# A change to a kernel

A Trainium2 kernel in raw Bass. Each change is traced through the code before it is run; then its result is given, and at the end why.

## The inputs

From the reference program:

~~~python
kernel_name = 'mk_lm_tower_d1_tok_ids512_r4_9d927a'
~~~

The reference program's inputs, by name, type and shape:

~~~text
x: int32 [2, 2048]
L0_tok_weight: float32 [64, 128]
L0_tok_end_ids: int32 [2]
L0_attn_Wq: float32 [8, 16]
L0_attn_Wk: float32 [8, 16]
L0_attn_Wv: float32 [8, 16, 16]
L0_attn_Wm: float32 [128, 128]
L0_ffn_ln_g: float32 [128]
L0_ffn_ln_b: float32 [128]
L0_ffn_w_r: float32 [8, 128]
L0_ffn_b_r: float32 [8]
L0_ffn_W1: float32 [8, 128, 512]
L0_ffn_b1: float32 [8, 512]
L0_ffn_W2: float32 [8, 512, 128]
L0_ffn_b2: float32 [8, 128]
~~~

## The kernel

This version passes the check below. Parts that the changes do not touch are left out, as marked.

~~~python
from contextlib import ExitStack
import numpy as np
import concourse.bass as bass
from concourse import mybir
F32 = mybir.dt.float32
F32R = mybir.dt.float32r
BF16 = mybir.dt.bfloat16
I32 = mybir.dt.int32
ALU = mybir.AluOpType
ACT = mybir.ActivationFunctionType
AX = mybir.AxisListType
P = 128
B, T, D = 2, 2048, 128
SYM = 64
STATES = 3
CLS = STATES * SYM
ROWS = B * CLS
NT = ROWS // P
H, HD = 8, 16
HA = HD + 1
VB = 2 * HA
LOW = 32
KR = LOW + B * H
Q_HI, Q_LO = 2 * LOW, 3 * LOW
E, DH = 8, 512
FT = DH // P
J = T // P
EPS = 1e-5
HALF = 64
PAIRS = H // 2
ABSENT = 1e18
BANK = 512
UNITS = NT * PAIRS
HT = 2 * B
def build(nc, x, weight, end_ids, columns, wv, wm, b_r, w1, ffn_columns, b2, w2, out):
    ctx = ExitStack()
    with ctx:
        def sb(name, shape, dt=F32):
            return ctx.enter_context(nc.sbuf_tensor(name, shape, dt))
        def sem(name):
            return ctx.enter_context(nc.semaphore(name))
        ps = ctx.enter_context(nc.psum_tensor("ps", [P, 8, BANK], F32))
# ... lines 43 to 50 left out
        br_row = sb("br_row", [P, E])
        ffn_cols = sb("ffn_cols", [P, E + E * FT])
        wr_t = ffn_cols[:, 0:E]
        b1_col = ffn_cols[:, E:].rearrange("p (e t) -> p e t", e=E)
        b2_rows = sb("b2_rows", [P, E, D])
        w1_f = sb("w1_f", [P, E, DH])
        w2_f = sb("w2_f", [P, E, FT, D])
        w1_hi = sb("w1_hi", [P, E, DH], F32R)
        w1_lo = sb("w1_lo", [P, E, DH], F32R)
# ... lines 60 to 62 left out
        half_of_row = sb("half_of_row", [P, 2])
        iota_part = sb("iota_part", [P, 1])
        iota_row = sb("iota_row", [P, SYM], BF16)
        iota_code = sb("iota_code", [P, STATES])
# ... lines 67 to 71 left out
        before = sb("before", [P, E, E])
        neg_half = sb("neg_half", [P, NT])
        warm = sb("warm", [P, 1])
        warm2 = sb("warm2", [P, 1])
        x_f = sb("x_f", [P, B, J])
        ends_f = sb("ends_f", [P, 2])
# ... lines 78 to 93 left out
        cls_dram = nc.dram_tensor("cls_dram", [1, B * J * P], BF16).ap()
# ... lines 95 to 144 left out
        gate = sb("gate", [P, NT, E])
        acc = sb("acc", [P, NT, D])
        tab = sb("tab", [P, NT, 2, D], F32R)
        hid = prob_flat[:, 0:2 * FT * ROWS].rearrange("p (k t r) -> p k t r", k=2, t=FT)
        y = w1_f[:].rearrange("p e (j d) -> p (e j) d", d=D).rearrange("p (b j) d -> p b j d", b=B)
        x_in = sem("x_in")
# ... lines 151 to 171 left out
        var3_ready = sem("var3_ready")
        rstd3_ready = sem("rstd3_ready")
        xn_ready = sem("xn_ready")
        xf_ready = sem("xf_ready")
# ... lines 176 to 227 left out
        hnt_ready = sem("hnt_ready")
        hn_split = sem("hn_split")
        logit_done = sem("logit_done")
        logit_read = sem("logit_read")
        gap_ready = sem("gap_ready")
        tanh_ready = sem("tanh_ready")
# ... lines 234 to 238 left out
        acc_step = sem("acc_step")
# ... lines 240 to 248 left out
        dve_step = sem("dve_step")
        BK_H0, BK_XNT, BK_QV, BK_CNT, BK_CHAIN = 4, 5, 6, 7, 3
        BK_QUERY, BK_KEY, BK_CLS = 4, 3, 2
        DIRECT_BANKS = (0, 1)
        TURNED_BANKS = (2, 4, 5)
        NEAR_BANKS = (3, 2, 1)
        O_BANKS = (7, 6)
        CHAIN_BANKS = (3, 0, 3)
        ROUTE_BANKS = (4, 5, 4)
        FIRST_BANKS = (1, 2, 6)
        FIRST_DOWN = (7, 5, 4)
        TILE_COLS = (slice(0, P), slice(P, 2 * P), slice(HALF, HALF + P))
        HOT_RUN = J // 2
        HOT_STEPS = HT * J // HOT_RUN
        Y_GROUPS = B * J // 2
        OUTPUTS = [(0, 1), (1, 1)] + [(g, 2) for g in range(2, Y_GROUPS - 2, 2)] + [(Y_GROUPS - 2, 1), (Y_GROUPS - 1, 1)]
        SMALL = 3
        def heads_parts(i):
            return (1, 3, 4)[i]
        def tile(i):
            return slice(i * P, (i + 1) * P)
        def att_bank(i):
            return CHAIN_BANKS[i]
        def down_bank(e, i):
            return FIRST_DOWN[i] if e == 0 else 4 + ((e - 1) * NT + i) % 4
        EARLY = E // 2
        def weigh_step(e, i):
            if e < EARLY:
                return NT + 3 * NT * e + i + 1
            return NT + 3 * NT * EARLY + NT * (e - EARLY) + i + 1
        def bias_step(e, i):
            return NT + 3 * NT * (e // 2) + NT + NT * (e % 2) + i + 1
        def direct_bank(n):
            return ps[:, DIRECT_BANKS[n % 2], 0:CLS * 2]
        def turned_bank(n):
            return ps[:, TURNED_BANKS[n % 3], 0:ROWS]
        block = ctx.enter_context(nc.Block())
        @block.sync
        def _(sp):
            sp.dma_start(x_i[:], x.rearrange("b (p j) -> p b j", p=P)).then_inc(x_in, 16)
            sp.dma_start(emb[:], weight).then_inc(emb_in, 16)
            sp.dma_start(wv_rows[:], wv).then_inc(wv_in, 16)
            for i in range(4):
                sp.dma_start(w1_f[:, 2 * i:2 * i + 2, :],
                             w1[2 * i:2 * i + 2].rearrange("e d f -> d e f")).then_inc(w1_in[i], 16)
            for i in range(4):
                for e in (2 * i, 2 * i + 1):
                    sp.dma_start(w2_f[:, e], w2[e].rearrange("(t f) d -> f t d", f=P)).then_inc(w2_in[i], 16)
            sp.dma_start(b2_rows[:].rearrange("p e d -> p (e d)"), b2.to_broadcast([P, E * D])).then_inc(b2_in, 16)
            sp.wait_ge(clsrow_ready, 1)
            sp.dma_start(cls_dram.rearrange("o (k p) -> (o k) p", p=P), cls_row[:]).then_inc(clsdram_out, 16)
            sp.wait_ge(clsdram_out, 16)
            sp.dma_start(cls_all[:].rearrange("p k t -> p (k t)"),
                         cls_dram.to_broadcast([P, B * J * P])).then_inc(clsall_in, 16)
            for n, (g, size) in enumerate(OUTPUTS):
                b, j = g * 2 // J, g * 2 % J
                sp.wait_ge(y_ready, g + size)
                sp.dma_start(out[b].rearrange("(p j) d -> p j d", j=J)[:, j:j + 2 * size, :],
                             y[:, b, j:j + 2 * size, :]).then_inc(y_out, 16)
            sp.wait_ge(y_out, 16 * len(OUTPUTS))
        @block.gpsimd
        def _(pool):
            n = 0
            def step(ins):
                nonlocal n
                n += 1
                ins.then_inc(pool_step, 1)
            def settle():
                pool.wait_ge(pool_step, n)
            G = nc.gpsimd
            step(G.memset(ident[:], 0.0))
# ... lines 320 to 323 left out
            G.affine_select(out=ident[:], in_=ident[:], compare_op=ALU.not_equal, fill=1.0,
                            base=0, pattern=[[-1, P]], channel_multiplier=1).then_inc(ident_ready, 1)
            G.iota(iota_part[:], pattern=[[0, 1]], base=0, channel_multiplier=1,
                   allow_small_or_imprecise_dtypes=True).then_inc(ident_ready, 1)
            G.iota(iota_row[:], pattern=[[1, SYM]], base=0, channel_multiplier=0,
# ... lines 329 to 353 left out
            for b in range(B):
                step(G.affine_select(out=state_absent[:], in_=state_absent[:], compare_op=ALU.not_equal,
                                     fill=ABSENT, base=-STATES * b, pattern=[[-1, STATES]],
                                     channel_multiplier=1))
                settle()
            G.affine_select(out=before[:], in_=before[:], compare_op=ALU.is_gt, fill=0.0, base=0,
                            pattern=[[1, E], [-1, E]], channel_multiplier=0).then_inc(select_ready, 1)
            step(G.memset(keys_hl[:].bitcast(F32), 0.0))
            settle()
            G.memset(keys_hl[Q_HI:Q_HI + H].bitcast(F32), -1.0).then_inc(key_zero, 1)
            G.memset(keys_hl[Q_LO:Q_LO + H].bitcast(F32), -1.0).then_inc(key_zero, 1)
            pool.wait_ge(key_zero, 2)
            pool.wait_ge(var_ready, 1)
            G.tensor_tensor(rstd[:, 1, 0:2], var[:, 1, 0:2], neg_half[:, 0:2], ALU.pow).then_inc(rstd_ready, 1)
            def low_w1(e):
                pool.wait_ge(w1_hi_ready, e)
                G.tensor_tensor(w1_lo[:, e], w1_f[:, e], w1_hi[:, e].bitcast(F32), ALU.subtract).then_inc(w1_lo_ready, 1)
            def root(i, k):
                pool.wait_ge(var3_ready, 2 * i + 2 - k)
                G.tensor_tensor(rstd3[:, i, k:k + 1], var3[:, i, k:k + 1], neg_half[:, 0:1],
                                ALU.pow).then_inc(rstd3_ready, 1)
            pool.wait_ge(var_ready, 2)
            G.tensor_tensor(rstd[:, 0], var[:, 0], neg_half[:], ALU.pow).then_inc(rstd_ready, 1)
            def weigh_counts():
                pool.wait_ge(values_copied, 2)
                pool.wait_ge(row_masks, 2)
                step(G.tensor_tensor(count_half[:], count[:].unsqueeze(2)
                                     .to_broadcast([P, B * STATES, 2]), half_of_row[:].unsqueeze(1)
                                     .to_broadcast([P, B * STATES, 2]), ALU.mult))
                settle()
                pool.wait_ge(value_zero, 1)
                for b in range(B):
                    G.tensor_copy(v_cnt[:, :, :, b * VB:(b + 1) * VB].rearrange("p s k (m e) -> p s k m e", m=2)[..., HD],
                                  count_half[:, b * STATES:(b + 1) * STATES].unsqueeze(2)
                                  .to_broadcast([P, STATES, PAIRS, 2])).then_inc(v_ready, 1)
            def weigh_values(b):
                heads_of = [P, PAIRS, 2, HD]
                for st in range(STATES):
                    G.tensor_tensor(v_cnt[:, st, :, b * VB:(b + 1) * VB].rearrange("p k (m e) -> p k m e", m=2)[..., 0:HD],
                                    v_rows[:, st * D:(st + 1) * D].rearrange("p (k m e) -> p k m e", k=PAIRS, m=2),
                                    count_half[:, b * STATES + st].unsqueeze(1).unsqueeze(3).to_broadcast(heads_of),
                                    ALU.mult).then_inc(v_ready, 1)
            weigh_counts()
            weigh_values(0)
            weigh_values(1)
            pool.wait_ge(base_coef, 1)
            for i in range(NT):
                G.tensor_scalar(u_h0[:, i], h0[:, i], base_scale[:, i:i + 1], base_shift[:, i:i + 1], ALU.mult,
                                ALU.add).then_inc(u_ready, 1)
            pool.wait_ge(side_ready, PAIRS - 1)
            pool.wait_ge(last_side, 2)
            for e in range(1, 6):
                low_w1(e)
            for k in (1, 0):
                for i in range(NT):
                    root(i, k)
            pool.wait_ge(hn_split, 2 * NT)
            for e in range(6, E):
                low_w1(e)
        @block.scalar
        def _(act):
            act.dma_start(ends_i[:], end_ids.to_broadcast([P, 2])).then_inc(end_in, 16)
            act.dma_start(cols[:], columns).then_inc(cols_in, 16)
            for dst, src in ((wm_sb[:], wm), (br_row[:], b_r.to_broadcast([P, E])), (ffn_cols[:], ffn_columns)):
                act.dma_start(dst, src).then_inc(small_in, 16)
            act.wait_ge(ident_ready, 2)
            nc.scalar.activation(warm[:], iota_part[:], ACT.Exp, scale=-1.0)
            act.wait_ge(query_zero, 1)
            act.wait_ge(row_masks, 1)
            nc.scalar.activation(query_side[0:KR].rearrange("p (b q) -> p b q", b=B),
                                 batch_of_row[0:KR].unsqueeze(2).to_broadcast([KR, B, CLS]), ACT.Copy).then_inc(batch_rows, 1)
            nc.scalar.activation(v_cnt[:, :, :, B * VB:P].rearrange("p s k n -> p (s k) n"),
                                 ident[:, 0:P - B * VB].unsqueeze(1).to_broadcast([P, STATES * PAIRS, P - B * VB]),
                                 ACT.Copy, scale=0.0).then_inc(value_zero, 1)
            for n, (a, z) in enumerate(((0, 2), (2, 3))):
                act.wait_ge(h0_done, n + 1)
                nc.scalar.activation(h0[:, a:z], ps[:, BK_H0, a * D:z * D].rearrange("p (t d) -> p t d", d=D),
                                     ACT.Copy).then_inc(h0_ready, 1)
            def high_w1(e):
                act.wait_ge(w1_in[e // 2], 16)
                nc.scalar.activation(w1_hi[:, e], w1_f[:, e], ACT.Copy).then_inc(w1_hi_ready, 1)
            def squares(n):
                k, st = n // STATES, n % STATES
                act.wait_ge(turned_done, n + 1)
                nc.scalar.activation(prob[:, k, st], turned_bank(n), ACT.Square, scale=0.5).then_inc(square_ready, 1)
            def spread_near(i):
                act.wait_ge(closest_ready, PAIRS * (i + 1))
                nc.scalar.activation(near[:, i], closest[:, i].unsqueeze(2).to_broadcast([P, H, SYM]), ACT.Square,
                                     scale=0.5).then_inc(near_ready, 1)
            def exps(i, k):
                act.wait_ge(shift_ready, i * PAIRS + k + 1)
                p = prob[:, k, :, tile(i)]
                nc.scalar.activation(p, p, ACT.Exp, scale=-1.0).then_inc(prob_ready, 1)
            def turn_heads(i):
                act.wait_ge(headst_done, i + 1)
                nc.scalar.activation(heads_t[:, i], ps[:, att_bank(i), 2 * P:3 * P], ACT.Copy).then_inc(headst_ready, 1)
            def take_residual(i):
                act.wait_ge(mean_read, i + 1)
                nc.scalar.activation(h1[:, i], ps[:, att_bank(i), 3 * P:4 * P], ACT.Copy).then_inc(h1_ready, 1)
            def take_rows(i):
                act.wait_ge(hnt_done, i + 1)
                nc.scalar.activation(hn_t[:, tile(i)], ps[:, ROUTE_BANKS[i], 0:P], ACT.Identity, scale=g_col,
                                     bias=b_col).then_inc(hnt_ready, 1)
            for e in range(1, 5):
                high_w1(e)
            act.wait_ge(xnt_ready, 1)
            nc.scalar.activation(xn_twice[:], ps[:, BK_XNT, 0:CLS].rearrange("p (s c) -> p s c", s=STATES).unsqueeze(2)
                                 .to_broadcast([P, STATES, 2, SYM]), ACT.Copy).then_inc(twice_ready, 1)
            high_w1(5)
            act.wait_ge(queryrow_done, 1)
            nc.scalar.activation(query_side[Q_HI:Q_LO + H].rearrange("p (b q) -> p b q", b=B),
                                 ps[Q_HI:Q_LO + H, BK_QUERY, 0:CLS].unsqueeze(1).to_broadcast([Q_LO + H - Q_HI, B, CLS]),
                                 ACT.Copy).then_inc(query_split, 1)
            high_w1(6)
            act.wait_ge(clsrow_done, 1)
            nc.scalar.activation(cls_row[:], ps[0:B * J, BK_CLS, 0:P], ACT.Copy).then_inc(clsrow_ready, 1)
            high_w1(7)
            def spread_keys(h):
                act.wait_ge(key_split, 2)
                nc.scalar.activation(key_side[:, :, h], keys_hl[:].bitcast(F32), ACT.Copy,
                                     scale=head_of_row[:, h:h + 1]).then_inc(last_side, 1)
            spread_keys(H - 2)
            spread_keys(H - 1)
            act.wait_ge(count_done, 1)
            nc.scalar.activation(count[:], ps[:, BK_CNT, 256:256 + B * STATES], ACT.Copy).then_inc(values_copied, 1)
            act.wait_ge(v_done, 1)
            nc.scalar.activation(v_rows[:], ps[:, BK_QV, 0:STATES * D], ACT.Copy).then_inc(values_copied, 1)
            act.wait_ge(cols_in, 16)
            for n in range(5):
                squares(n)
            spread_near(0)
            for n in range(5, 9):
                squares(n)
            spread_near(1)
            for n in range(9, 12):
                squares(n)
                exps(0, n - 9)
            exps(0, 3)
            spread_near(2)
            for k in range(PAIRS):
                exps(1, k)
            turn_heads(0)
            for k in range(PAIRS):
                exps(2, k)
            take_residual(0)
            act.wait_ge(small_in, 16 * SMALL)
            def first_gelu(i, f):
                act.wait_ge(first_done, i + 1)
                nc.scalar.activation(hid[:, 0, f, tile(i)], ps[:, FIRST_BANKS[i], f * P:(f + 1) * P], ACT.Gelu,
                                     bias=b1_col[:, 0, f:f + 1]).then_inc(first_ready, 1)
            turn_heads(1)
            turn_heads(2)
            take_residual(1)
            take_rows(0)
            nc.scalar.activation(warm2[:], iota_part[:], ACT.Gelu)
            take_residual(2)
            take_rows(1)
            first_gelu(0, 0)
            first_gelu(0, 1)
            first_gelu(0, 2)
            first_gelu(0, 3)
            take_rows(2)
            for f in range(FT):
                first_gelu(1, f)
            for f in range(FT):
                first_gelu(2, f)
            for e in range(1, E):
                for f in range(FT):
                    n = (e - 1) * FT + f
                    if n == 1:
                        act.wait_ge(gap_ready, 1)
                        nc.scalar.activation(pair_tanh[:], pair_gap[:], ACT.Tanh).then_inc(tanh_ready, 1)
                    act.wait_ge(up_done, n + 1)
                    if e >= 2:
                        act.wait_ge(down_done, NT * (e - 1))
                    nc.scalar.activation(hid[:, e % 2, f], ps[:, f, 0:ROWS], ACT.Gelu,
                                         bias=b1_col[:, e, f:f + 1]).then_inc(gelu_ready, 1)
            for g in range(Y_GROUPS):
                act.wait_ge(y_done, g + 1)
                nc.scalar.activation(y[:, g * 2 // J, g * 2 % J:g * 2 % J + 2],
                                     ps[:, g % 8, :].rearrange("p (j k d) -> p j k d", j=2, k=2)[:, :, 0],
                                     ACT.Copy).then_inc(y_hi, 1)
        @block.vector
        def _(dve):
            n = 0
            def step(ins):
                nonlocal n
                n += 1
                ins.then_inc(dve_step, 1)
            def settle():
                dve.wait_ge(dve_step, n)
            V = nc.vector
            step(V.memset(end_hot[:], 0.0))
            step(V.memset(carry_row[:, P:P + 1], 0.0))
            dve.wait_ge(ident_ready, 2)
            V.tensor_reduce(batch_of_row[:], ident[:].rearrange("p (j b h) -> p b j h", b=B, h=H), AX.XY,
                            ALU.add).then_inc(row_masks, 1)
            step(V.tensor_reduce(head_of_row[:], ident[:].rearrange("p (j h) -> p h j", h=H), AX.X, ALU.add))
            V.tensor_reduce(half_of_row[:], ident[:].rearrange("p (m c) -> p m c", m=2), AX.X, ALU.add).then_inc(row_masks, 1)
            dve.wait_ge(end_in, 16)
            step(V.tensor_copy(ends_f[:], ends_i[:]))
            dve.wait_ge(x_in, 16)
            V.tensor_copy(x_f[:], x_i[:]).then_inc(xf_ready, 1)
            settle()
            dve.wait_ge(xf_ready, 1)
            step(V.tensor_scalar(code0[:], x_f[:], ends_f[:, 0:1], 2.0, ALU.is_equal, ALU.mult))
            settle()
            step(V.scalar_tensor_tensor(out=code[:], in0=x_f[:], scalar=ends_f[:, 1:2], in1=code0[:],
                                        op0=ALU.is_equal, op1=ALU.max))
            settle()
            step(V.tensor_scalar(no_end[:], code[:], 0.0, None, ALU.is_equal))
            settle()
            for b in range(B):
                V.tensor_tensor_scan(local[:, b, ::-1], no_end[:, b, ::-1], code[:, b, ::-1], 0.0,
                                     ALU.mult, ALU.add).then_inc(total_ready, 1)
            for s, k in ((1, 1), (2, 0)):
                step(V.tensor_scalar(end_hot[:, s:s + 1], iota_part[0:SYM], ends_f[0:SYM, k:k + 1], 1.5,
                                     ALU.is_equal, ALU.mult))
            settle()
            blocks = [SYM, 4, SYM]
            V.tensor_tensor(gather[:], ident[0:SYM, 0:SYM].unsqueeze(1).to_broadcast(blocks),
                            end_hot[:].unsqueeze(2).to_broadcast(blocks), ALU.add).then_inc(gather_ready, 1)
            def hot_symbols(q):
                c = slice(q * J // 4, (q + 1) * J // 4)
                block = [P, J // 4, B, SYM]
                V.tensor_tensor(hot_sym[:, c], x_f[:].rearrange("p b j -> p j b")[:, c].unsqueeze(3).to_broadcast(block),
                                iota_row[:].unsqueeze(1).unsqueeze(1).to_broadcast(block), ALU.is_equal).then_inc(hot_ready, 1)
# ... lines 581 to 657 left out
            def residual_coefficients():
                dve.wait_ge(rstd_ready, 2)
                step(V.tensor_scalar(base_scale[:], rstd[:, 0], 1.0, None, ALU.add))
                V.scalar_tensor_tensor(out=base_shift[:], in0=mv[:, :, 0], scalar=-1.0, in1=rstd[:, 0], op0=ALU.mult,
                                       op1=ALU.mult).then_inc(base_coef, 1)
            dve.wait_ge(keyrow_done, 1)
            dve.wait_ge(key_zero, 2)
            key_rows = ps[:, BK_KEY, 0:CLS].rearrange("p (s c) -> p s c", s=STATES)
            V.tensor_copy(keys_hl[0:KR], key_rows[0:KR]).then_inc(key_split, 1)
            dve.wait_ge(key_split, 1)
            V.tensor_tensor(keys_hl[LOW:KR], key_rows[LOW:KR], keys_hl[LOW:KR].bitcast(F32), ALU.subtract).then_inc(key_split, 1)
            dve.wait_ge(key_split, 2)
            settle()
            def spread_keys(k):
                pair = [P, STATES, 2, SYM]
                V.tensor_tensor(key_side[:, :, 2 * k:2 * k + 2], keys_hl[:].bitcast(F32).unsqueeze(2).to_broadcast(pair),
                                head_of_row[:, 2 * k:2 * k + 2].unsqueeze(1).unsqueeze(3).to_broadcast(pair),
                                ALU.mult).then_inc(side_ready, 1)
            def closest_keys(i, k):
                n = i * PAIRS + k
                dve.wait_ge(direct_done, n + 1)
                V.tensor_reduce(closest[:, i, 2 * k:2 * k + 2],
                                direct_bank(n).rearrange("p (s m c) -> p m s c", s=STATES, m=2), AX.XY, ALU.min,
                                apply_absolute_value=True).then_inc(closest_ready, 1)
            def shift(i, k):
                dve.wait_ge(square_ready, STATES * (k + 1))
                dve.wait_ge(neart_done, i + 1)
                p = prob[:, k, :, tile(i)]
                V.tensor_tensor(p, p, ps[:, NEAR_BANKS[i], k * P:(k + 1) * P].unsqueeze(1).to_broadcast([P, STATES, P]),
                                ALU.subtract).then_inc(shift_ready, 1)
            def class_ids():
                for t, a, z, own, first in ((0, 0, P, 1, 0), (1, 0, HALF, 1, P), (1, HALF, P, 0, -1), (2, 0, HALF, 0, -1),
                                            (2, HALF, P, 1, -HALF), (3, 0, P, 1, HALF)):
                    step(V.tensor_scalar(hot_id[a:z, t:t + 1], iota_part[a:z], float(own), float(first), ALU.mult,
                                         ALU.add))
            def normalise_heads(i):
                dve.wait_ge(o_done, PAIRS * (i + 1))
                o = (ps[:, O_BANKS[i % 2]].rearrange("p (k n) -> p k n", k=PAIRS)[:, :, 0:B * VB]
                     .rearrange("p k (b m e) -> p b k m e", b=B, m=2))
                rows = ((0, P, i // 2),) if i != 1 else ((0, HALF, 0), (HALF, P, 1))
                for a, z, b in rows:
                    step(V.reciprocal(rden[a:z, i], o[a:z, b, :, :, HD]))
                settle()
                for a, z, b in rows:
                    V.tensor_tensor(heads[a:z, i], o[a:z, b, :, :, 0:HD], rden[a:z, i].unsqueeze(3)
                                    .to_broadcast([z - a, PAIRS, 2, HD]), ALU.mult).then_inc(heads_ready, 1)
            def residual(i):
                dve.wait_ge(att_done, i + 1)
                V.bn_stats(stats3[:, i], ps[:, att_bank(i), 3 * P:4 * P]).then_inc(mean_read, 1)
                dve.wait_ge(mean_read, i + 1)
                step(V.bn_aggr(mv3[:, i], stats3[:, i]))
                settle()
                V.tensor_scalar(var3[:, i, 1:2], mv3[:, i, 1:2], 1.0 + EPS, EPS * EPS, ALU.mult, ALU.add).then_inc(var3_ready, 1)
                V.tensor_scalar(var3[:, i, 0:1], mv3[:, i, 1:2], EPS, None, ALU.add).then_inc(var3_ready, 1)
            def double_norm(i):
                dve.wait_ge(rstd3_ready, i + 1)
                dve.wait_ge(h1_ready, i + 1)
                V.tensor_scalar(hn[:, i], h1[:, i], mv3[:, i, 0:1], rstd3[:, i, 1:2], ALU.subtract, ALU.mult).then_inc(hn_ready, 1)
            def split_rows(i):
                c = slice(i * P, (i + 1) * P)
                dve.wait_ge(hnt_ready, i + 1)
                V.tensor_copy(hn_hi[:, c], hn_t[:, c]).then_inc(hn_split, 1)
                dve.wait_ge(hn_split, 2 * i + 1)
                V.tensor_tensor(hn_lo[:, c], hn_t[:, c], hn_hi[:, c].bitcast(F32), ALU.subtract).then_inc(hn_split, 1)
            def read_logits(i):
                dve.wait_ge(logit_done, i + 1)
                V.tensor_tensor(logit[:, i], ps[:, ROUTE_BANKS[i], P:P + E], br_row[:], ALU.add).then_inc(logit_read, 1)
            def base_rows(i):
                dve.wait_ge(rstd3_ready, NT + i + 1)
                step(V.tensor_scalar(acc[:, i], h1[:, i], mv3[:, i, 0:1], rstd3[:, i, 0:1], ALU.subtract, ALU.mult))
                settle()
                V.tensor_tensor(acc[:, i], h1[:, i], acc[:, i], ALU.add).then_inc(acc_step, 1)
            spread_keys(0)
            spread_keys(1)
            residual_coefficients()
            spread_keys(2)
            for u in range(2 * PAIRS):
                closest_keys(u // PAIRS, u % PAIRS)
            for k in range(PAIRS):
                shift(0, k)
                closest_keys(2, k)
            shift(1, 0)
            shift(1, 1)
            normalise_heads(0)
            shift(1, 2)
            shift(1, 3)
            for k in range(PAIRS):
                shift(2, k)
            dve.wait_ge(small_in, 16 * SMALL)
            residual(0)
            normalise_heads(1)
            normalise_heads(2)
            double_norm(0)
            residual(1)
            residual(2)
            double_norm(1)
            split_rows(0)
            double_norm(2)
            read_logits(0)
            split_rows(1)
            read_logits(1)
            split_rows(2)
            read_logits(2)
            dve.wait_ge(logit_read, NT)
            pairs = [P, NT, E, E]
            other = logit[:].unsqueeze(2).to_broadcast(pairs)
            own = logit[:].unsqueeze(3).to_broadcast(pairs)
            step(V.tensor_tensor(tie, other, own, ALU.is_equal))
            step(V.tensor_tensor(above[:], other, own, ALU.is_gt))
            settle()
            step(V.tensor_tensor(tie, tie, before[:].unsqueeze(1).to_broadcast(pairs), ALU.mult))
            settle()
            step(V.tensor_tensor(above[:], above[:], tie, ALU.add))
            settle()
            step(V.tensor_reduce(rank[:], above[:], AX.X, ALU.add))
            settle()
            step(V.scalar_tensor_tensor(out=pair_logit[:], in0=rank[:], scalar=2.0, in1=logit[:], op0=ALU.is_lt,
                                        op1=ALU.mult))
            step(V.tensor_scalar(pair_half[:], rank[:], 2.0, 0.5, ALU.is_lt, ALU.mult))
            settle()
            step(V.tensor_reduce(pair_sum[:, :, 0], pair_logit[:], AX.X, ALU.add))
            settle()
            V.scalar_tensor_tensor(out=pair_gap[:], in0=pair_sum[:].to_broadcast([P, NT, E]), scalar=-0.5, in1=logit[:],
                                   op0=ALU.mult, op1=ALU.add).then_inc(gap_ready, 1)
            dve.wait_ge(tanh_ready, 1)
            step(V.scalar_tensor_tensor(out=gate[:], in0=pair_tanh[:], scalar=1.0, in1=pair_half[:], op0=ALU.add, op1=ALU.mult))
            def weigh_bias(e, i):
                dve.wait_ge(acc_step, bias_step(e, i) - NT)
                V.scalar_tensor_tensor(out=acc[:, i], in0=b2_rows[:, e], scalar=gate[:, i, e:e + 1], in1=acc[:, i],
                                       op0=ALU.mult, op1=ALU.add).then_inc(acc_step, 1)
            def weigh(e, i):
                dve.wait_ge(down_done, e * NT + i + 1)
                dve.wait_ge(acc_step, weigh_step(e, i) - NT)
                V.scalar_tensor_tensor(out=acc[:, i], in0=ps[:, down_bank(e, i), 0:D], scalar=gate[:, i, e:e + 1],
                                       in1=acc[:, i], op0=ALU.mult, op1=ALU.add).then_inc(acc_step, 1)
            def make_table(i):
                dve.wait_ge(acc_step, weigh_step(E - 1, i))
                V.tensor_copy(tab[:, i, 0], acc[:, i]).then_inc(table_ready, 1)
                dve.wait_ge(table_ready, 2 * i + 1)
                V.tensor_tensor(tab[:, i, 1], acc[:, i], tab[:, i, 0].bitcast(F32), ALU.subtract).then_inc(table_ready, 1)
            def one_hot(g):
                t, j = g // (J // HOT_RUN), g % (J // HOT_RUN) * HOT_RUN
                dve.wait_ge(clsall_in, 16)
                k = t // 2 * J + j
                V.tensor_scalar(hot[:, t, j:j + HOT_RUN], cls_all[:, k:k + HOT_RUN],
                                hot_id[:, t:t + 1], None, ALU.is_equal).then_inc(hot_out, 1)
            for i in range(NT):
                base_rows(i)
            class_ids()
            settle()
            dve.wait_ge(b2_in, 16)
            for e in range(E - 1):
                for i in range(NT):
                    weigh(e, i)
                if e < EARLY:
                    for g in (2 * e, 2 * e + 1):
                        for i in range(NT):
                            weigh_bias(g, i)
                        one_hot(g)
            for i in range(NT):
                weigh(E - 1, i)
                make_table(i)
            for g in range(Y_GROUPS):
                dve.wait_ge(y_hi, g + 1)
                dst = y[:, g * 2 // J, g * 2 % J:g * 2 % J + 2]
                V.tensor_tensor(dst, ps[:, g % 8, :].rearrange("p (j k d) -> p j k d", j=2, k=2)[:, :, 1], dst,
                                ALU.add).then_inc(y_ready, 1)
        @block.tensor
        def _(pe):
            M = nc.tensor.matmul
            gathered = gather[:].rearrange("k s c -> k (s c)")
            def embed(i):
                return M(ps[:, BK_H0, i * D:(i + 1) * D], gathered[:, TILE_COLS[i]], emb[:], start=True, stop=True)
            def emit_counts(q):
                pe.wait_ge(hot_ready, q + 1)
                for j in range(q * J // 4, (q + 1) * J // 4):
                    mm = M(ps[0:B * STATES, BK_CNT, 128:128 + B * SYM], hot_code[:, j].rearrange("p b s -> p (b s)"),
                           hot_sym[:, j].rearrange("p b c -> p (b c)"), start=(j == 0), stop=(j == J - 1))
                return mm
            pe.wait_ge(total_ready, B)
            pe.wait_ge(ident_ready, 2)
            nc.tensor.transpose(ps[0:B, BK_CNT, 0:P], local[:, :, 0], ident[:]).then_inc(total_done, 1)
            pe.wait_ge(emb_in, 16)
            pe.wait_ge(gather_ready, 1)
            embed(0)
            embed(1).then_inc(h0_done, 1)
            pe.wait_ge(carry_ready, 1)
            nc.tensor.transpose(ps[:, BK_XNT, 2 * P:2 * P + B], carry_row[:, 1:P + 1],
                                ident[0:B, 0:B]).then_inc(carry_done, 1)
            pe.wait_ge(h0_ready, 1)
            embed(2).then_inc(h0_done, 1)
            pe.wait_ge(code_ready, 1)
            for q in range(3):
                emit_counts(q)
            for i in range(2):
                pe.wait_ge(xn_ready, i + 1)
                xt = nc.tensor.transpose(ps[:, BK_XNT, i * P:(i + 1) * P], xn[:, i], ident[:])
            xt.then_inc(xnt_done, 1)
            emit_counts(3).then_inc(countrow_done, 1)
            pe.wait_ge(xnt_ready, 1)
            pe.wait_ge(kq_ready, 2)
            kq = kq_cols[:].rearrange("p g n -> p (g n)")
            pe.wait_ge(h0_ready, 2)
            M(ps[:, BK_QUERY, 0:CLS], kq, xn_t[:, 0:CLS], start=True, stop=True).then_inc(queryrow_done, 1)
            M(ps[:, BK_KEY, 0:CLS], kq, xn_t[:, 0:CLS], start=True, stop=False)
            pe.wait_ge(cls_ready, 1)
# ... lines 864 to 871 left out
            def values():
                pe.wait_ge(diag_ready, 1)
                pe.wait_ge(twice_ready, 1)
                for st in range(STATES):
                    mm = M(ps[:, BK_QV, st * D:(st + 1) * D], xn_twice[:, st].rearrange("p m c -> p (m c)"), wv_diag[:],
                           start=True, stop=True)
                mm.then_inc(v_done, 1)
            def wait_side(k):
                if k < PAIRS - 1:
                    pe.wait_ge(side_ready, k + 1)
                else:
                    pe.wait_ge(last_side, 2)
            def direct(n):
                i, k = n // PAIRS, n % PAIRS
                if i == 0:
                    wait_side(k)
                if n == 0:
                    pe.wait_ge(query_split, 2)
                    pe.wait_ge(batch_rows, 1)
                if n >= 2:
                    pe.wait_ge(closest_ready, n - 1)
                M(direct_bank(n), query_side[:, tile(i)],
                  key_side[:, :, 2 * k:2 * k + 2].rearrange("p s m c -> p s (m c)"), start=True,
                  stop=True).then_inc(direct_done, 1)
# ... lines 896 to 908 left out
            def turn_near(i):
                pe.wait_ge(near_ready, i + 1)
                if i == 0:
                    pe.wait_ge(key_split, 2)
                elif i == 1:
                    pe.wait_ge(square_ready, PAIRS * STATES - 2)
                for k in range(PAIRS):
                    mm = nc.tensor.transpose(ps[:, NEAR_BANKS[i], k * P:(k + 1) * P],
                                             near[:, i, 2 * k:2 * k + 2].rearrange("p m c -> p (m c)"), ident[:])
                mm.then_inc(neart_done, 1)
            def weighted(i, k):
                pe.wait_ge(prob_ready, i * PAIRS + k + 1)
                if i == 0 and k == 0:
                    pe.wait_ge(clsrow_ready, 1)
                    pe.wait_ge(v_ready, B + B * STATES)
                if k == 0 and i >= 2:
                    pe.wait_ge(heads_ready, heads_parts(i - 2))
                for st in range(STATES):
                    mm = M(ps[:, O_BANKS[i % 2], k * P:(k + 1) * P], prob[:, k, st, tile(i)], v_cnt[:, st, k],
                           start=(st == 0), stop=(st == STATES - 1))
                mm.then_inc(o_done, 1)
            def turn_back(i):
                pe.wait_ge(heads_ready, heads_parts(i))
                if i == 0:
                    pe.wait_ge(shift_ready, PAIRS)
                elif i == 2:
                    pe.wait_ge(h1_ready, 1)
                nc.tensor.transpose(ps[:, att_bank(i), 2 * P:3 * P], heads[:, i].rearrange("p k m d -> p (k m d)"),
                                    ident[:]).then_inc(headst_done, 1)
            def output(i):
                if i == 0:
                    pe.wait_ge(small_in, 16 * SMALL)
                pe.wait_ge(u_ready, i + 1)
                pe.wait_ge(headst_ready, i + 1)
                M(ps[:, att_bank(i), 3 * P:4 * P], ident[:], u_h0[:, i], start=True, stop=False)
                M(ps[:, att_bank(i), 3 * P:4 * P], heads_t[:, i], wm_sb[:], start=False, stop=True).then_inc(att_done, 1)
            def turn_rows(i):
                pe.wait_ge(hn_ready, i + 1)
                if i == 2:
                    pe.wait_ge(logit_read, 1)
                nc.tensor.transpose(ps[:, ROUTE_BANKS[i], 0:P], hn[:, i], ident[:]).then_inc(hnt_done, 1)
            def route(i):
                pe.wait_ge(hnt_ready, i + 1)
                M(ps[:, ROUTE_BANKS[i], P:P + E], hn_t[:, i * P:(i + 1) * P], wr_t, start=True, stop=True).then_inc(logit_done, 1)
            values()
            for n in range(8):
                direct(n)
                turned(n)
            turn_near(0)
            for n in range(8, 12):
                direct(n)
                turned(n)
            turn_near(1)
            for k in range(PAIRS):
                weighted(0, k)
            turn_near(2)
            weighted(1, 0)
            weighted(1, 1)
            turn_back(0)
            weighted(1, 2)
            output(0)
            weighted(1, 3)
            weighted(2, 0)
            weighted(2, 1)
            weighted(2, 2)
            weighted(2, 3)
            def first_up(i, f):
                if f == 0:
                    pe.wait_ge(hnt_ready, i + 1)
                    if i == 0:
                        pe.wait_ge(w1_in[0], 16)
                        pe.wait_ge(shift_ready, UNITS)
                    if i == 2:
                        pe.wait_ge(heads_ready, heads_parts(1))
                mm = M(ps[:, FIRST_BANKS[i], f * P:(f + 1) * P], w1_f[:, 0, f * P:(f + 1) * P], hn_t[:, tile(i)],
                       start=True, stop=True)
                if f == FT - 1:
                    mm.then_inc(first_done, 1)
            def first_down(i):
                if i == 0:
                    pe.wait_ge(w2_in[0], 32)
                    pe.wait_ge(heads_ready, heads_parts(2))
                else:
                    pe.wait_ge(logit_read, i + 1)
                for f in range(FT):
                    pe.wait_ge(first_ready, FT * i + f + 1)
                    mm = M(ps[:, FIRST_DOWN[i], 0:D], hid[:, 0, f, tile(i)], w2_f[:, 0, f], start=(f == 0), stop=(f == FT - 1))
                mm.then_inc(down_done, 1)
            turn_back(1)
            turn_back(2)
            output(1)
            turn_rows(0)
            output(2)
            for f in range(FT):
                first_up(0, f)
            route(0)
            turn_rows(1)
            for f in range(FT):
                first_up(1, f)
            route(1)
            turn_rows(2)
            first_down(0)
            route(2)
            for f in range(FT):
                first_up(2, f)
            first_down(1)
            def up(e, f):
                k = (e - 1) * FT + f
                pe.wait_ge(w1_lo_ready, e)
                if k >= 4:
                    pe.wait_ge(gelu_ready, k - 3)
                elif f == 0:
                    pe.wait_ge(hn_split, 2 * NT)
                    pe.wait_ge(h1_ready, NT)
                    pe.wait_ge(first_ready, 2 * FT)
                dst = ps[:, f, 0:ROWS]
                c = slice(f * P, (f + 1) * P)
                M(dst, w1_hi[:, e, c], hn_hi[:], start=True, stop=False)
                M(dst, w1_hi[:, e, c], hn_lo[:], start=False, stop=False)
                return M(dst, w1_lo[:, e, c], hn_hi[:], start=False, stop=True)
            def down(e, i):
                m = (e - 1) * NT + i
                if i == 0:
                    pe.wait_ge(w2_in[e // 2], 32)
                    pe.wait_ge(gelu_ready, FT * e)
                if m >= 4:
                    pe.wait_ge(acc_step, weigh_step(1 + (m - 4) // NT, (m - 4) % NT))
                elif m == 0:
                    pe.wait_ge(first_ready, NT * FT)
                    pe.wait_ge(acc_step, weigh_step(0, NT - 1))
                for f in range(FT):
                    mm = M(ps[:, down_bank(e, i), 0:D], hid[:, e % 2, f, tile(i)], w2_f[:, e, f], start=(f == 0), stop=(f == FT - 1))
                mm.then_inc(down_done, 1)
            for e in range(1, E):
                for f in range(FT):
                    up(e, f).then_inc(up_done, 1)
                for i in range(NT):
                    if e > 1:
                        down(e - 1, i)
                    elif i == NT - 1:
                        first_down(i)
            for i in range(NT):
                down(E - 1, i)
            pe.wait_ge(gelu_ready, (E - 1) * FT)
            pe.wait_ge(hot_out, HOT_STEPS)
            for g in range(Y_GROUPS):
                b, j0 = g * 2 // J, g * 2 % J
                pe.wait_ge(table_ready, 4 if g < 4 else 6)
                if g >= 8:
                    pe.wait_ge(y_ready, g - 7)
                whole, shared = ((0, 0), (1, 1)) if b == 0 else ((3, 2), (2, 1))
                for k in range(2):
                    dst = ps[:, g % 8, k * 2 * D:(k + 1) * 2 * D]
                    for n, (t, i) in enumerate((whole, shared)):
                        mm = M(dst, hot[:, t, j0 + k], tab[:, i].rearrange("p k d -> p (k d)"), start=(n == 0), stop=(n == 1))
                mm.then_inc(y_done, 1)
def kernel(**inputs):
# ... lines 1066 to 1068 left out
    laid = {
# ... lines 1070 to 1076 left out
        "w1": pre["L0_ffn_W1"],
        "ffn_columns": np.concatenate([pre["L0_ffn_w_r"].T, pre["L0_ffn_b1"].reshape(E * FT, P).T], 1),
        "b2": pre["L0_ffn_b2"].reshape(1, E * D),
        "w2": pre["L0_ffn_W2"],
# ... lines 1081 to 1083 left out
    for name, a in laid.items():
        a = np.ascontiguousarray(a)
        arrays[f"in_{name}"] = a
        args.append(nc.dram_tensor(f"in_{name}", a.shape, mybir.dt.from_np(a.dtype), kind="ExternalInput").ap())
    args.append(nc.dram_tensor("out_y", (B, T, D), F32, kind="ExternalOutput").ap())
# ... lines 1089 to 1092 left out
~~~

## The check

Each version is built for the chip and then run in the instruction-level simulator with its race detector on. The run must end, and the outputs must be finite and agree with the reference within bounds. A version can fail by a data race, a semaphore race, a deadlock, NaN or inf, wrong values, a read of memory that it has not written, or a refusal by the build. The simulator fills memory that was never written with NaN and refuses most reads of bytes that still belong to an earlier tile. The race detector takes semaphore waits and drains, with what follows from them, as order. Queue order serves between TensorE's matmuls and transposes, except in the row-tile case below; on another engine it does not order a compute instruction's write after an earlier compute instruction's read, whatever the distance. It also counts as data races, when nothing orders them, two engines on one PSUM bank and 32-partition quadrant, reads included; two matmuls from different row tiles of one tiling mode into one bank and quadrant; and two Pool instructions in which different Q7 cores both read or both write the same 16 partitions, the cores being counted from each operand's start partition. A wait on an engine's compute instruction covers its earlier compute instructions. Most reads of SBUF or PSUM bytes last written under another tensor's name are refused, padding included.

## Change 1, to the kernel above

~~~diff
--- before.py
+++ after.py
@@ -402,14 +402,11 @@
                                 ALU.add).then_inc(u_ready, 1)
             pool.wait_ge(side_ready, PAIRS - 1)
             pool.wait_ge(last_side, 2)
-            for e in range(1, 6):
+            for e in range(1, E):
                 low_w1(e)
-            for k in (1, 0):
-                for i in range(NT):
-                    root(i, k)
-            pool.wait_ge(hn_split, 2 * NT)
-            for e in range(6, E):
-                low_w1(e)
+            for i in range(NT):
+                root(i, 1)
+                root(i, 0)
         @block.scalar
         def _(act):
             act.dma_start(ends_i[:], end_ids.to_broadcast([P, 2])).then_inc(end_in, 16)
@@ -495,6 +492,7 @@
             turn_heads(0)
             for k in range(PAIRS):
                 exps(2, k)
+            nc.scalar.activation(warm2[:], iota_part[:], ACT.Gelu)
             take_residual(0)
             act.wait_ge(small_in, 16 * SMALL)
             def first_gelu(i, f):
@@ -502,16 +500,15 @@
                 nc.scalar.activation(hid[:, 0, f, tile(i)], ps[:, FIRST_BANKS[i], f * P:(f + 1) * P], ACT.Gelu,
                                      bias=b1_col[:, 0, f:f + 1]).then_inc(first_ready, 1)
             turn_heads(1)
+            take_rows(0)
+            take_residual(1)
             turn_heads(2)
-            take_residual(1)
-            take_rows(0)
-            nc.scalar.activation(warm2[:], iota_part[:], ACT.Gelu)
-            take_residual(2)
-            take_rows(1)
             first_gelu(0, 0)
             first_gelu(0, 1)
+            take_residual(2)
             first_gelu(0, 2)
             first_gelu(0, 3)
+            take_rows(1)
             take_rows(2)
             for f in range(FT):
                 first_gelu(1, f)
@@ -520,7 +517,7 @@
             for e in range(1, E):
                 for f in range(FT):
                     n = (e - 1) * FT + f
-                    if n == 1:
+                    if n == FT:
                         act.wait_ge(gap_ready, 1)
                         nc.scalar.activation(pair_tanh[:], pair_gap[:], ACT.Tanh).then_inc(tanh_ready, 1)
                     act.wait_ge(up_done, n + 1)
@@ -710,7 +707,7 @@
                 V.tensor_scalar(var3[:, i, 1:2], mv3[:, i, 1:2], 1.0 + EPS, EPS * EPS, ALU.mult, ALU.add).then_inc(var3_ready, 1)
                 V.tensor_scalar(var3[:, i, 0:1], mv3[:, i, 1:2], EPS, None, ALU.add).then_inc(var3_ready, 1)
             def double_norm(i):
-                dve.wait_ge(rstd3_ready, i + 1)
+                dve.wait_ge(rstd3_ready, 2 * i + 1)
                 dve.wait_ge(h1_ready, i + 1)
                 V.tensor_scalar(hn[:, i], h1[:, i], mv3[:, i, 0:1], rstd3[:, i, 1:2], ALU.subtract, ALU.mult).then_inc(hn_ready, 1)
             def split_rows(i):
@@ -723,7 +720,7 @@
                 dve.wait_ge(logit_done, i + 1)
                 V.tensor_tensor(logit[:, i], ps[:, ROUTE_BANKS[i], P:P + E], br_row[:], ALU.add).then_inc(logit_read, 1)
             def base_rows(i):
-                dve.wait_ge(rstd3_ready, NT + i + 1)
+                dve.wait_ge(rstd3_ready, 2 * i + 2)
                 step(V.tensor_scalar(acc[:, i], h1[:, i], mv3[:, i, 0:1], rstd3[:, i, 0:1], ALU.subtract, ALU.mult))
                 settle()
                 V.tensor_tensor(acc[:, i], h1[:, i], acc[:, i], ALU.add).then_inc(acc_step, 1)
@@ -746,14 +743,16 @@
             dve.wait_ge(small_in, 16 * SMALL)
             residual(0)
             normalise_heads(1)
+            double_norm(0)
+            base_rows(0)
             normalise_heads(2)
-            double_norm(0)
             residual(1)
+            split_rows(0)
             residual(2)
             double_norm(1)
-            split_rows(0)
+            read_logits(0)
+            base_rows(1)
             double_norm(2)
-            read_logits(0)
             split_rows(1)
             read_logits(1)
             split_rows(2)
@@ -779,6 +778,7 @@
             settle()
             V.scalar_tensor_tensor(out=pair_gap[:], in0=pair_sum[:].to_broadcast([P, NT, E]), scalar=-0.5, in1=logit[:],
                                    op0=ALU.mult, op1=ALU.add).then_inc(gap_ready, 1)
+            base_rows(2)
             dve.wait_ge(tanh_ready, 1)
             step(V.scalar_tensor_tensor(out=gate[:], in0=pair_tanh[:], scalar=1.0, in1=pair_half[:], op0=ALU.add, op1=ALU.mult))
             def weigh_bias(e, i):
@@ -801,14 +801,13 @@
                 k = t // 2 * J + j
                 V.tensor_scalar(hot[:, t, j:j + HOT_RUN], cls_all[:, k:k + HOT_RUN],
                                 hot_id[:, t:t + 1], None, ALU.is_equal).then_inc(hot_out, 1)
-            for i in range(NT):
-                base_rows(i)
-            class_ids()
-            settle()
             dve.wait_ge(b2_in, 16)
             for e in range(E - 1):
                 for i in range(NT):
                     weigh(e, i)
+                if e == 0:
+                    class_ids()
+                    settle()
                 if e < EARLY:
                     for g in (2 * e, 2 * e + 1):
                         for i in range(NT):
@@ -971,7 +970,10 @@
             weighted(2, 0)
             weighted(2, 1)
             weighted(2, 2)
+            turn_back(1)
+            turn_rows(0)
             weighted(2, 3)
+            output(1)
             def first_up(i, f):
                 if f == 0:
                     pe.wait_ge(hnt_ready, i + 1)
@@ -994,24 +996,23 @@
                     pe.wait_ge(first_ready, FT * i + f + 1)
                     mm = M(ps[:, FIRST_DOWN[i], 0:D], hid[:, 0, f, tile(i)], w2_f[:, 0, f], start=(f == 0), stop=(f == FT - 1))
                 mm.then_inc(down_done, 1)
-            turn_back(1)
+            first_up(0, 0)
+            first_up(0, 1)
             turn_back(2)
-            output(1)
-            turn_rows(0)
+            first_up(0, 2)
+            first_up(0, 3)
             output(2)
-            for f in range(FT):
-                first_up(0, f)
             route(0)
             turn_rows(1)
+            first_down(0)
             for f in range(FT):
                 first_up(1, f)
             route(1)
             turn_rows(2)
-            first_down(0)
-            route(2)
+            first_down(1)
             for f in range(FT):
                 first_up(2, f)
-            first_down(1)
+            route(2)
             def up(e, f):
                 k = (e - 1) * FT + f
                 pe.wait_ge(w1_lo_ready, e)
~~~

### Trace

1. Hunks in order.
 - Pool: `low_w1` runs for e = 1..7 at once. The wait `hn_split, 2 * NT` goes. Roots run (i,1),(i,0) per tile.
 - ACT: the `warm2` Gelu moves before `take_residual(0)`; `take_rows(0)`, the residuals, `turn_heads(2)` and the first gelus are reordered; Tanh moves from n == 1 to n == FT.
 - DVE waits: `rstd3_ready` becomes 2i+1 in `double_norm` and 2i+2 in `base_rows`.
 - DVE order: `base_rows(0)` and `(1)` move up, as does `split_rows(0)`; `base_rows(2)` goes between `pair_gap` and the tanh wait; `class_ids()`/`settle()` move to after the e == 0 weighs.
 - PE: `turn_back(1)`, `turn_rows(0)`, `output(1)` move among the weighted units; `first_up(0,*)`, `turn_back(2)`, `first_down(0/1)` and `route(2)` are reordered. Banks are 0, 1, 2, 3, 4, 5, 6, 7.

2. Does the Pool hunk lose an order? `low_w1(6)` and `(7)` read `w1_f` and `w1_hi`, and write `w1_lo`, a tensor of its own name. Each waits `w1_hi_ready, e`. ACT reaches `high_w1(7)` before its key spreads, so the counts arrive. The removed wait guarded none of these three buffers. The later overwrite of `w1_f` through `y` is behind PE's `w1_lo_ready, 7`.

3. Root counts: `root(i, k)` waits `var3_ready` 2i+2-k, so (0,1) waits 1, (0,0) waits 2, (1,1) waits 3, (2,0) waits 6. DVE increments k=1 first, then k=0. `rstd3_ready` is 1 after (0,1), 2 after (0,0), 5 after (2,1) and 6 after (2,0). The new waits 2i+1 (1,3,5) and 2i+2 (2,4,6) name exactly those.

4. Could the new order deadlock?
 - PE `turn_back(1)` needs `heads_ready` 3. DVE gives it in `normalise_heads(1)` after `residual(0)`, which needs only `output(0)` and o_done 8.
 - PE `turn_rows(0)` needs `hn_ready` 1, from `double_norm(0)`, now before `normalise_heads(2)`. That needs h1_ready 1, and ACT's `take_residual(0)` follows exps already fed.
 - `weighted(2,3)` then gives o_done 12, which `normalise_heads(2)` awaits.
 - `output(1)` needs headst_ready 2, from ACT `turn_heads(1)`.
 - ACT `take_rows(0)` needs hnt_done 1, and `take_residual(1)` needs mean_read 2 from `residual(1)`. Both are fed.
 - `turn_heads(2)` needs headst_done 3, reached after `first_up(0,1)`; `first_gelu(0,0)` needs first_done 1, issued before `output(2)`. `take_residual(2)` then needs att_done 3 through `residual(2)`, which sits behind `split_rows(0)` (hnt_ready 1).
 No cycle so far.

5. Second half of the same run.
 - PE `route(0)`, `turn_rows(1)` (hn_ready 2), `first_down(0)` (first_ready 1..4, ACT's four gelus), `first_up(1)` (hnt_ready 2), `route(1)`.
 - `turn_rows(2)` needs hn_ready 3 and logit_read 1, both issued on DVE before `split_rows(1)`. ACT `take_rows(2)` follows, then `first_gelu(1,f)` feeds `first_down(1)`, which also needs logit_read 2, and that needs only `route(1)`.
 - `route(2)` gives logit_done 3 and so gap_ready.
 - Tanh at n = 4 waits gap_ready 1; the e = 1 gelus need up_done 1..4 only. `down(1,0)` waits acc_step for the last expert-0 weigh, behind tanh, but the four `up(2,f)` before it need only gelu_ready 1..4 and w1_lo_ready 2. ACT's gelu at n = 4 waits down_done 3, and `first_down(2)` was issued before. No cycle.

6. Do moved PSUM writes meet other engines?
 - `turn_back(1)` writes bank 0, last read by DVE `closest_keys(2,2)`; heads_ready 3 comes from a later DVE instruction, so it covers that read.
 - `turn_rows(0)` writes bank 4, last read by ACT's `squares(10)`. hn_ready 1 follows DVE's wait on h1_ready 1, which follows ACT's squares.
 - `first_up(0,0)` writes bank 1: `shift_ready, UNITS` covers `shift(2,3)`.
 - `turn_back(2)` writes bank 3: h1_ready 1 follows mean_read 1, so both readers are done.
 - `first_down(0)` writes bank 7: heads_ready 4 covers `normalise_heads(2)`.
 - `up(1,*)` in banks 0..3: h1_ready 3 and first_ready 8. `down(1,2)` in bank 6 comes after first_ready 12.

7. `hid` overlays `prob`. `first_gelu(0,0)` waits first_done 1, whose matmul follows `weighted(2,3)` in the TensorE queue, so every `prob` reader is finished, and prob_ready 12 orders the exps. `hn`, `hn_t`, `tie` and others are declared in lines left out; `tie` is declared before `acc`, whose declaration is printed, so it is no view of `acc`.

8. `acc_step`: `base_rows(0,1,2)` bring 1, 2, 3 before any weigh, so all `weigh_step` numbers hold. Reads of h1 follow `double_norm`'s h1_ready waits. `class_ids` writes `hot_id` and settles before `one_hot(0)`.

9. What else did the removed block do between the gate and the first weigh? Formerly
 `step(V.scalar_tensor_tensor(out=gate[:], ...))`
was followed by `base_rows(i)`, each with a `settle()`, then `class_ids()` and `settle()`. Each such settle waits `dve_step` up to a number that includes the gate's own increment. Now the sequence is the gate step, then `dve.wait_ge(b2_in, 16)`, then `weigh(0, 0)`.

10. Does a remaining wait cover the gate write? `weigh(0,0)` waits `down_done, 1`: PE's `first_down(0)`, which depends on nothing of the gate. It waits `acc_step, weigh_step(0,0) - NT` = 3+0+0+1-3 = 1, given by `base_rows(0)`, long before the gate. `b2_in` is a DMA completion. None follows the gate, whose only increment is on `dve_step`. The next `settle()` is after `class_ids()`, later than all three e = 0 weighs. `weigh(0,1)` and `weigh(0,2)` wait acc_step 2 and 3, also base increments.

11. The read is `scalar=gate[:, i, e:e + 1]`, a [P,1] pointer scalar, in the very next engine instruction after the write. The Trainium skill's VectorE page ("The DRAIN you can't avoid") says the flush does not make a same-engine read-after-write safe, and that a [P,1] statistic used as the next op's scalar is read stale without a semaphore. The missing edge is static: no schedule supplies it.

12. Weighing: counts, banks and progress close; the unordered gate write and read in `weigh(0,0)` is present on every schedule and should be reported before wrong values can be compared. The forecast is a data race in SBUF on `gate`.

Verdict before the run: it fails with a data race (chance of passing: 4 in 100).

### Result

The version failed with a data race.

~~~text
RaceCondition: Single-core race (core 0)
READ(gate) without proper synchronization with prior op WRITE(gate) which is DVE instruction #126, but this READ is only synchronized with DVE instructions through #124.
Prior Instruction I-692 : DVE TensorScalarPtr wait:S[tanh_ready]>=1 out=[dt.float32@gate_set:[[24, 128], [1, 24]]] in=[dt.float32@pair_tanh_set:[[24, 128], [1, 24]], 1, dt.float32@pair_half_set:[[24, 128], [1, 24]]] op0=AluOpType.add reverse0=False op1=AluOpType.mult reverse1=False apply_transpose=False is_tensor_scalar_addr=False is_scalar_tensor_tensor=True is_tensor_tensor_scan=False negate_second_output=False  update:S[dve_step]++1
Current Instruction I-696 : DVE TensorScalarPtr wait:S[acc_step]>=1 out=[dt.float32@acc_set:[[384, 128], [1, 128]]] in=[dt.float32@ps_set+3584:[[4096, 128], [1, 128]], dt.float32@gate_set:[[24, 128], [1, 1]], dt.float32@acc_set:[[384, 128], [1, 128]]] op0=AluOpType.mult reverse0=False op1=AluOpType.add reverse1=False apply_transpose=False is_tensor_scalar_addr=False is_scalar_tensor_tensor=True is_tensor_tensor_scan=False negate_second_output=False  update:S[acc_step]++1
~~~

## Trying a fix

Steps 9 to 11 found this fault: I-692 is the gate write, DVE #126; I-696 is `weigh(0, 0)`, whose read is ordered only through #124. Its `acc_step` wait counts base rows. The repair is a `settle()` directly behind the gate step, serving every later reader.

~~~diff
--- before.py
+++ after.py
@@ -782,4 +782,5 @@
             dve.wait_ge(tanh_ready, 1)
             step(V.scalar_tensor_tensor(out=gate[:], in0=pair_tanh[:], scalar=1.0, in1=pair_half[:], op0=ALU.add, op1=ALU.mult))
+            settle()
             def weigh_bias(e, i):
                 dve.wait_ge(acc_step, bias_step(e, i) - NT)
~~~

The new wait takes `dve_step` up to the gate's own increment, so all weighs read a completed `gate`. It adds no increment and waits only on issued DVE work, so no count shifts and no deadlock arises. The printed bank waits, root counts and `acc_step` numbers still hold. The remaining risk is a buffer overlay in a left-out line, such as `tie` or `hn`, that the moved `take_rows(0)`, `split_rows(0)` or `base_rows` would now meet. Chance of passing: 86 in 100.

The patched version passed the check.

The run confirms that the wait closes the race and that no other fault shows in the check, the forecast's possible overlays in left-out lines included; the patched version was not run on a chip. The patch cures the fault and takes back no hunk. The first DVE engine instruction behind the new wait is `weigh(0, 0)`, itself a reader of `gate`. A `settle()` directly after the `b2_in` wait would also serve. No run tested any moved hunk alone.

## Why change 1 failed

The deciding rule, that queue order alone does not give a DVE write to a following read, is in the message. The Trainium skill's VectorE page agrees, as step 11 cites it. In the passing kernel the settles of the `base_rows` loop and of `class_ids()` stood between the gate and the weighs and waited on a `dve_step` count that included the gate. The reader is the next DVE engine instruction, so a chip could use stale gates (not run for this kernel).

The trace in hindsight. The forecast was right, and by the real cause. Steps 9 to 11 decided it, and they hold. Step 7's "`tie` is declared before `acc`" rests on left-out lines: no printed line declares `tie`, and part of the DVE block is left out too. The pass of the patched version, which keeps all the other reordering, settles for the check the doubts on progress, on the PSUM banks, on `tie` against `acc`, and on the root counts.

To carry over. When blocks between a VectorE write and its VectorE reader are moved away, list the semaphore waits inside them and check that some remaining wait counts the increment of the writer or of a later VectorE compute instruction, or that a drain stands between them, especially for a `[P,1]` scalar read by the next instruction.
